# A change to a kernel

A Trainium2 kernel in raw Bass. Each change is traced through the code before it is run; then its result is given, and at the end why.

## The inputs

From the reference program:

~~~python
kernel_name = 'mk_xattn_ffn_d1_seqx_r2_272f84'
~~~

The reference program's inputs, by name, type and shape:

~~~text
x: float32 [2, 1024, 2048]
ctx_4096: float32 [2, 2048, 2048]
L0_xattn_x1_scale: float32 [1]
L0_xattn_x1_zp: float32 [1]
L0_xattn_x2_scale: float32 [1]
L0_xattn_x2_zp: float32 [1]
L0_ffn_W_base: float32 [2048, 2048]
L0_ffn_b_base: float32 [2048]
L0_ffn_W_router: float32 [8, 2048]
L0_ffn_lora_A: float32 [8, 16, 2048]
L0_ffn_lora_B: float32 [8, 2048, 16]
~~~

## The kernel

This version passes the check below. Parts that the changes do not touch are left out, as marked.

~~~python
import concourse.bass as bass
from concourse import mybir
from contextlib import ExitStack
FP32 = mybir.dt.float32
FP16 = mybir.dt.float16
I32 = mybir.dt.int32
U8 = mybir.dt.uint8
ALU = mybir.AluOpType
ACT = mybir.ActivationFunctionType
AX = mybir.AxisListType
P = 128
BATCH = 2
TOKENS = 1024
D = 2048
KT = D // P
JT = D // P
CH = 512
NC = TOKENS // CH
W3 = 342
NCH = 3
QW = NCH * W3
WIDTH = [W3, W3, TOKENS - 2 * W3]
NEED = [3, 6, 8]
RING = 4
NQ = 3
TT = TOKENS // P
E, R = 8, 16
AR = E * R + E
# ... lines 29 to 33 left out
HALF = KT // 2
PAIRS = KT // 2
STEPS = BATCH * JT
GROUPS = [[0, 1, 2]] + [[n] for n in range(3, JT)] + [[JT, JT + 1]] + [[n] for n in range(JT + 2, STEPS)]
ORDER = [(n, c) for c in range(NCH) for n in range(3)]
# ... lines 39 to 50 stand in the diff
HOLES = 4
W_SLOTS = 10
PLAIN = NC * JT
DIFF_AT = [2, 3, 4, 6, 7, 8, 10, 11]
FIRST_MADE = {12: (0, 1), 13: (2, 3), 14: (4,), 15: (5, 6)}
# ... lines 56 to 62 left out
def xattn_ffn(nc, x, xT, ctx, s1, z1, s2, z2, w_t, w_n, bias, ar, b_t, outT):
    es = ExitStack()
    with es:
# ... lines 66 to 71 left out
        def place(name, shape, dtype, offset):
            return nc.alloc_sbuf_tensor_at(name, shape, dtype, offset=offset)
        def small(name, shape, dtype=FP32):
# ... lines 75 to 77 left out
            return place(name, shape, dtype, take(name, n * (2 if dtype == FP16 else 4)))
        XB = [take(f"xb{b}", JT * 2 * TOKENS * 2) for b in range(BATCH)]
        Q = take("q", KT * QW * 2)
        C = take("c", 2 * KT * P * 4)
        CR = take("cr", NQ * KT * P * 2)
        CU = take("cu", KT * P)
        ACC = take("acc", TOKENS * 4)
        XT = take("xt", 3 * TOKENS * 4)
        x2p = [place(f"x2p{b}", [P, JT, 2, TOKENS], FP16, XB[b]) for b in range(BATCH)]
        q1T = [place("q1T0", [P, KT, QW], FP16, XB[1]), place("q1T1", [P, KT, QW], FP16, Q)]
        ROW_AT = [XB[0], XB[1] + KT * QW * 2]
        ROW_SLOTS = [7, 2]
        rows = [[place(f"rows{b}_{s}", [P, D], FP32, ROW_AT[b] + s * D * 4) for s in range(ROW_SLOTS[b])] for b in range(BATCH)]
        q1u = [[place(f"q1u{b}_{s}", [P, D], U8, ROW_AT[b] + ROW_SLOTS[b] * D * 4 + s * D) for s in range(2)] for b in range(BATCH)]
# ... lines 92 to 98 stand in the diff
        ar_p = [small(f"ar_p{s}", [P, KT, AR1], FP16) for s in range(2)]
        w_p = [[place(f"w_p{s}_{h}", [P, KT, P], FP16, Q + (2 * s + h) * KT * P * 2) for h in range(2)] for s in range(2)]
        w_f = [place(f"w_f{s}", [P, HALF, P], FP32, Q + 4 * KT * P * 2 + s * HALF * P * 4) for s in range(2)]
        w_r = [place("w_r0", [P, D // 2], FP32, Q + 4 * KT * P * 2 + 2 * HALF * P * 4), place("w_r1", [P, D // 2], FP32, at["ar_p0"])]
        gt = place("gt", [P, TT, E, E], FP32, C)
        eq = place("eq", [P, TT, E, E], FP32, C + CH * 4)
        h_wide = place("h_wide", [P, P], FP32, C + CH * 4)
        cent = place("cent", [P, TT, E, R], FP32, C + 2 * CH * 4)
        natT = place("natT", [3 * TT, BATCH, P], FP32, C + 4 * CH * 4)
        logit = place("logit", [P, TT, E], FP32, C + 4 * CH * 4 + BATCH * P * 4)
        rank = place("rank", [P, TT, E], FP32, C + 4 * CH * 4 + BATCH * P * 4 + TT * E * 4)
        ex = place("ex", [P, TT, E], FP32, C + 4 * CH * 4 + BATCH * P * 4 + 2 * TT * E * 4)
        xd = [place(f"xd{s}", [P, TOKENS], FP32, C + s * TOKENS * 4) for s in range(2)]
        xd_p = [place(f"xd_p{s}", [P, 2, TOKENS], FP16, C + (2 + s) * TOKENS * 4) for s in range(2)]
        w_q = [place(f"w_q{s}", [P, 2, CH], FP32, C + s * 2 * CH * 4) for s in range(4)]
        rstdB = place("rstdB", [P, TOKENS], FP32, CR)
        meanB = place("meanB", [P, TOKENS], FP32, CR + TOKENS * 4)
        shiftB = place("shiftB", [P, TOKENS], FP32, CR + 2 * TOKENS * 4)
        HW_AT = [CU, XT]
        hwT = [[place(f"hwT{b}_{h}", [P, TOKENS], FP16, HW_AT[b] + h * TOKENS * 2) for h in range(2)] for b in range(BATCH)]
        TAIL = CU + 2 * TOKENS * 2
        b_f = [place(f"b_f{s}", [P, P], FP32, TAIL + s * P * 4) for s in range(2)]
        b_p = [[place(f"b_p{s}_{h}", [P, P], FP16, TAIL + 2 * P * 4 + (2 * s + h) * P * 2) for h in range(2)] for s in range(2)]
        U_AT = [Q + 7 * CH * 8, Q + 7 * CH * 8 + CH * 4, XT + 2 * CH * 4, XT + 3 * CH * 4]
        u = [place(f"u{s}", [P, CH], FP32, U_AT[s]) for s in range(4)]
        sq = [place(f"sq{s}", [P, CH], FP32, XT + (4 + s) * CH * 4) for s in range(2)]
        SLOT_AT = [Q + n * CH * 8 for n in (6, 4, 5, 0, 1, 2)]
        w_slot = [place(f"w_slot{s}", [P, 2, 2, CH], FP16, SLOT_AT[s]) for s in range(W_SLOTS - HOLES)]
        p1c = place("p1c", [P, CH], FP32, Q + 3 * CH * 8)
        u2 = place("u2", [P, CH], FP32, Q + 3 * CH * 8 + CH * 4)
        u3 = place("u3", [P, CH], FP32, CU)
        ct = place("ct", [P, CH], FP32, CU + CH * 4)
# ... lines 131 to 134 left out
        stats = [small(f"stats{s}", [P, 4, 6]) for s in range(2)]
# ... lines 136 to 165 left out
        S1, Z1, S2, Z2 = pc(0), pc(1), pc(2), pc(3)
        IS1, IS2, C1, C2, D1, D2 = pc(4), pc(5), pc(6), pc(7), pc(8), pc(9)
        RC1, RC2, LO1, HI1, LO2, HI2 = pc(10), pc(11), pc(12), pc(13), pc(14), pc(15)
# ... lines 169 to 173 left out
        pair = [es.enter_context(nc.psum_tensor(f"pair{i}", [P, 2 * CH], FP32)) for i in range(4)]
        bank = [pair[i // 2][:, (i % 2) * CH:(i % 2 + 1) * CH] for i in range(8)]
        scratch = nc.dram_tensor("scratch", [8, P], FP32, kind="Internal").ap()
        x_kept = nc.dram_tensor("x_kept", [JT, P, TOKENS], FP32, kind="Internal").ap()
        xd_kept = nc.dram_tensor("xd_kept", [JT, P, 2, TOKENS], FP16, kind="Internal").ap()
        nat_rows = nc.dram_tensor("nat_rows", [BATCH, 3, TOKENS], FP32, kind="Internal").ap()
        def sem(name):
            return es.enter_context(nc.semaphore(name))
# ... lines 182 to 185 left out
        par_step = sem("par_step")
        half_landed = sem("half_landed")
        const_ready = sem("const_ready")
        ones_set = sem("ones_set")
        rows_landed = [[sem(f"rows_landed{b}_{s}") for s in range(ROW_SLOTS[b])] for b in range(BATCH)]
        ln_stat = sem("ln_stat")
# ... lines 192 to 196 left out
        q1_turned = sem("q1_turned")
        q1T_copied = sem("q1T_copied")
        bound_step = sem("bound_step")
        bound_wide = sem("bound_wide")
        bound_turned = sem("bound_turned")
# ... lines 202 to 208 stand in the diff
        x_stored = [sem(f"x_stored{s}") for s in range(3)]
        y_ready = sem("y_ready")
        y_taken = sem("y_taken")
        hi_done = sem("hi_done")
        sq_done = sem("sq_done")
# ... lines 214 to 307 left out
        def w_of(i, p, part):
            s = (PRODUCTS * i + p) % W_SLOTS
            if s < HOLES:
                return x2p[1][:, 2 * s:2 * s + 2, part, CH:TOKENS]
            return w_slot[s - HOLES][:, part, :, :]
        first, second = slice(0, CH), slice(CH, TOKENS)
# ... lines 314 to 325 left out
            h, c = QUARTERS[q]
            return 1, i + UNITS * h, c
        OUTS = PLAIN + 4 * UNITS
        LAST = [slice(h * CH // 2, (h + 1) * CH // 2) for h in range(2)]
# ... lines 330 to 335 stand in the diff
            def load_rows(T):
                b = T // TT
                s, use = T % ROW_SLOTS[b], (T % TT) // ROW_SLOTS[b]
                if use:
                    sp.wait_ge(q1_bytes, T - ROW_SLOTS[b] + 1)
                if T == 0:
                    sp.dma_start(rows[b][s][:, 0:D // 2], x[T, :, 0:D // 2]).then_inc(half_landed, 16)
                    sp.dma_start(rows[b][s][:, D // 2:D], x[T, :, D // 2:D]).then_inc(rows_landed[b][s], 16)
                    return
                sp.dma_start(rows[b][s][:, :], x[T, :, :]).then_inc(rows_landed[b][s], 16)
            def load_ctx(n):
                if n >= 2:
                    sp.wait_ge(ctx_bytes, n - 1)
                sp.dma_start(ctx_f[n % 2][:, :], ctx[n // JT, n % JT, :, :, :].rearrange("p k n -> p (k n)")).then_inc(ctx_landed[n % 2], 16)
            def load_xt(n):
# ... lines 351 to 356 left out
                sp.dma_start(xt[n % 3][:, :], xT[j * P:(j + 1) * P, b * TOKENS:(b + 1) * TOKENS]).then_inc(xt_landed[n % 3], 16)
            load_rows(0)
            load_rows(1)
            load_rows(2)
            load_ctx(0)
            load_rows(3)
            load_rows(4)
            load_ctx(1)
            load_rows(5)
            load_rows(6)
            load_ctx(2)
            load_rows(7)
# ... lines 369 to 371 left out
            load_xt(2)
            load_rows(TT)
            load_rows(TT + 1)
            sp.dma_start(bias_s[:, :], bias).then_inc(par_landed, 16)
# ... lines 376 to 381 stand in the diff
                    load_ctx(n + 3)
                if n in LOAD_AT:
                    load_rows(LOAD_AT[n])
                if n == JT - 1:
# ... lines 386 to 406 left out
            def rows_in(b, c):
# ... lines 408 to 410 left out
                t = slice(c * CH, (c + 1) * CH) if b else slice(0, TOKENS)
                for m, dst in enumerate((rstdB, meanB, shiftB)):
                    sp.dma_start(dst[:, t], nat_rows[b, m:m + 1, t].to_broadcast([P, t.stop - t.start])).then_inc(spread_landed[b + c], 16)
            def load_x(m):
                b, j, c = out_at(m)
                sp.wait_ge(stored[m % 4], 16 * (m // 4))
                sp.dma_start(u[m % 4][:, :], x_kept[j, :, c * CH:(c + 1) * CH]).then_inc(xr_landed[m % 4], 16)
            def store(m):
                b, j, c = out_at(m)
                sp.wait_ge(u_ready, m + 1)
                sp.dma_start(outT[j * P:(j + 1) * P, b * TOKENS + c * CH:b * TOKENS + (c + 1) * CH], u[m % 4][:, :]).then_inc(stored[m % 4], 16)
# ... lines 422 to 465 left out
            sp.wait_ge(y_ready, len(ORDER))
# ... lines 467 to 475 left out
            for n in range(STEPS - 3, STEPS):
                sp.wait_ge(x_stored[n % 3], 16 * kept(n))
            sp.wait_ge(lo_done, STEPS)
            sp.wait_ge(acc_done, STEPS)
# ... lines 480 to 492 left out
            for j in range(1, JT):
                if j in DIFF_AT:
                    load_xd(DIFF_AT.index(j))
# ... lines 496 to 514 left out
                if j in DIFF_AT:
                    store_xd(DIFF_AT.index(j))
# ... lines 517 to 545 left out
            for h in range(2):
                sp.wait_ge(last_ready[h], 1)
                t0 = b * TOKENS + c * CH
# ... lines 549 to 552 left out
        def _(act):
            A = nc.scalar
# ... lines 555 to 557 left out
            A.activation(colt[:, 0:1], onesF[:, :], ACT.Sqrt)
            def ln_std_of(g):
                t0, w = LN_GROUPS[g]
                act.wait_ge(ln_var, g + 1)
                A.activation(std1[:, t0:t0 + w], lnt[g % 2][:, 0, 0:w], ACT.Sqrt).then_inc(ln_std, 1)
            def ln_bytes_of(T):
                b = T // TT
                g, m = LN_OF[T]
                act.wait_ge(ln_scale, g + 1)
                if T % TT >= 2:
                    act.wait_ge(q1_turned, T - 1)
                A.activation(q1u[b][T % 2][:, :].rearrange("p (m k e) -> p m e k", e=2, k=P),
                             rows[b][T % ROW_SLOTS[b]][:, :].rearrange("p (m e k) -> p m e k", e=2, k=P), ACT.Identity,
                             bias=lnt[g % 2][:, 5, m:m + 1], scale=lnt[g % 2][:, 4, m:m + 1]).then_inc(q1_bytes, 1)
            def ln_copy(T):
                b, t = T // TT, T % TT
                act.wait_ge(q1_turned, T + 1)
# ... lines 575 to 585 stand in the diff
                A.activation(xt[n % 3][:, :], xt[n % 3][:, :], ACT.Identity, bias=colt[:, n % 2:n % 2 + 1]).then_inc(col_added, 1)
            def hi_of(n):
                b, j = n // JT, n % JT
                act.wait_ge(col_added, n + 1)
                if j == 0:
                    act.wait_ge(xscale_ready, b + 1)
                A.activation(x2p[b][:, j, 0, :], xt[n % 3][:, :], ACT.Copy, scale=xs[:, b, 0:1]).then_inc(hi_done, 1)
                if b:
                    act.dma_start(x_kept[j, :, :], xt[n % 3][:, :]).then_inc(x_stored[n % 3], 16)
            def sq_of(n):
                if n >= 1:
                    act.wait_ge(acc_done, n)
                A.activation(pair[2][:, :], xt[n % 3][:, :], ACT.Square).then_inc(sq_done, 1)
# ... lines 599 to 641 stand in the diff
                    ln_copy(BYTES_AT[n - 1])
                if n == JT + 7:
                    act.wait_ge(ar_scaled, 1)
                    A.activation(ar_p[0][:, :, 0:AR], ar_f[:, :, :], ACT.Copy, scale=asc[:, 0:1]).then_inc(ar_hi, 1)
            def w_sums(j):
                if j >= 2:
                    act.wait_ge(w_bound, j - 1)
                for s in range(2):
                    act.wait_ge(wr_landed[s], 16 * (j + 1))
                    r = w_row(j, s)
                    A.activation(r[:, :], r[:, :], ACT.Copy, accum_out=wst[:, j % 2, s, 1:2]).then_inc(w_copied, 1)
                    act.wait_ge(w_copied, 2 * j + s + 1)
                    A.activation(r[:, :], r[:, :], ACT.Abs, accum_out=wst[:, j % 2, s, 0:1]).then_inc(w_summed, 1)
            def w_high(j):
# ... lines 656 to 658 left out
                for s in range(2):
                    act.wait_ge(wf_landed[s], 16 * (j + 1))
                    A.activation(w_p[j % 2][0][:, s * HALF:(s + 1) * HALF, :], w_f[s][:, :, :], ACT.Copy,
                                 scale=wsc[:, j, 0, 0:1]).then_inc(w_hi, 1)
            def lora_of(m):
# ... lines 664 to 674 left out
                A.activation(sq[m % 2][:, :], lora_bank(m)[:, :], ACT.Copy, scale=by).then_inc(lora_taken, 1)
            def xd_high(k):
# ... lines 677 to 679 left out
                for s in range(2):
                    A.activation(xd_p[s][:, 0, :], xd[s][:, :], ACT.Copy, scale=xsT[:, 0:1]).then_inc(xd_hi, 1)
            def s_high(i, k):
# ... lines 683 to 685 left out
                if k in SUMS:
                    act.wait_ge(wq_sum, 4 * i + SUMS.index(k) + 1)
# ... lines 688 to 698 left out
                A.activation(w_of(i, p, 0), w_q[s][:, :, :], ACT.Copy, scale=usc[:, i % 2, (3 if by == 4 else 2):(4 if by == 4 else 3)]).then_inc(s_hi, 1)
            def p1_copy(i):
# ... lines 701 to 703 left out
                A.activation(p1c[:, :], product_bank(i, 0)[:, :], ACT.Copy).then_inc(p1_copied, 1)
            w_sums(0)
            w_high(0)
            for b in range(BATCH):
                act.wait_ge(nat_step, 4 * b + 3)
                A.activation(nv[:, b, 2, :], nv[:, b, 1, :], ACT.Sqrt).then_inc(nat_std, 1)
                act.wait_ge(route_step, 14 * b + 10)
                A.activation(ex[:, :, :], logit[:, :, :], ACT.Exp).then_inc(route_exp, 1)
                act.wait_ge(nat_turned, b + 1)
                A.activation(natT[:, b, :], nat_bank(b)[0:3 * TT, 0:P], ACT.Copy).then_inc(nat_copied, 1)
# ... lines 714 to 717 left out
            for n in range(STEPS - 3, STEPS):
# ... lines 719 to 721 left out
            for j in range(1, JT):
# ... lines 723 to 728 left out
                if j in DIFF_AT:
                    xd_high(DIFF_AT.index(j))
# ... lines 731 to 753 left out
        def _(dve):
            V = nc.vector
            def ln_stats_of(T):
                b, s = T // TT, T % 2
                g, m = LN_OF[T]
                t0, w = LN_GROUPS[g]
                row = rows[b][T % ROW_SLOTS[b]]
                if T:
                    dve.wait_ge(rows_landed[b][T % ROW_SLOTS[b]], 16 * ((T % TT) // ROW_SLOTS[b] + 1))
                    for q in range(4):
                        ins = V.bn_stats(stats[s][:, q, :], row[:, q * 512:(q + 1) * 512])
                    ins.then_inc(ln_stat, 1)
                dve.wait_ge(ln_stat, 2 * T + 1)
                V.bn_aggr(mv[g % 2][:, m, :], stats[s][:, :, :].rearrange("p a m -> p (a m)")).then_inc(ln_stat, 1)
                if m < w - 1:
                    return
                if g >= 2:
                    dve.wait_ge(q1_bytes, LN_GROUPS[g - 1][0])
                dve.wait_ge(ln_stat, 2 * T + 2)
                V.tensor_copy(mean1[:, t0:t0 + w], mv[g % 2][:, 0:w, 0])
                V.tensor_scalar(lnt[g % 2][:, 0, 0:w], mv[g % 2][:, 0:w, 1], EPS, None, ALU.add).then_inc(ln_var, 1)
            def ln_scale_of(g):
                t0, w = LN_GROUPS[g]
                n = lnt[g % 2]
                dve.wait_ge(ln_std, g + 1)
                V.reciprocal(n[:, 1, 0:w], std1[:, t0:t0 + w]).then_inc(ln_newton, 1)
                dve.wait_ge(ln_newton, 4 * g + 1)
                V.scalar_tensor_tensor(n[:, 2, 0:w], n[:, 1, 0:w], -0.5, n[:, 1, 0:w], ALU.mult, ALU.mult).then_inc(ln_newton, 1)
                dve.wait_ge(ln_newton, 4 * g + 2)
                V.tensor_tensor(n[:, 2, 0:w], n[:, 2, 0:w], n[:, 0, 0:w], ALU.mult).then_inc(ln_newton, 1)
                dve.wait_ge(ln_newton, 4 * g + 3)
                V.scalar_tensor_tensor(n[:, 3, 0:w], n[:, 2, 0:w], 1.5, n[:, 1, 0:w], ALU.add, ALU.mult).then_inc(ln_newton, 1)
                dve.wait_ge(ln_newton, 4 * g + 4)
                V.tensor_scalar(n[:, 4, 0:w], n[:, 3, 0:w], IS1, None, ALU.mult)
                V.scalar_tensor_tensor(n[:, 6, 0:w], n[:, 3, 0:w], NIS1, mv[g % 2][:, 0:w, 0], ALU.mult, ALU.mult).then_inc(ln_shift, 1)
                dve.wait_ge(ln_shift, g + 1)
                V.tensor_scalar(n[:, 5, 0:w], n[:, 6, 0:w], Z1, None, ALU.add).then_inc(ln_scale, 1)
            def bound(b):
# ... lines 792 to 795 left out
                V.scalar_tensor_tensor(bnd[:, :], std1[:, b * TT:(b + 1) * TT], SQRT_D, bnd[:, :], ALU.mult, ALU.add).then_inc(bound_step, 1)
# ... lines 797 to 799 left out
                V.tensor_scalar(red[:, 1:2], red[:, 0:1], YB, 1e-30, ALU.add, ALU.max).then_inc(bound_step, 1)
# ... lines 801 to 809 left out
                V.tensor_scalar(xs[:, b, 1:2], red[:, 2:3], 2.0 ** -14, None, ALU.mult).then_inc(nat_prev, 1)
                dve.wait_ge(nat_prev, b + 1)
                V.tensor_scalar(xs[:, b, 0:1], red[:, 3:4], 2.0 ** 14, None, ALU.mult).then_inc(xscale_ready, 1)
            def ctx_ready_of(n):
# ... lines 814 to 820 stand in the diff
                if c == 0:
                    dve.wait_ge(xt_landed[n % 3], 16 * (n // 3 + 1))
                else:
                    dve.wait_ge(y_taken, POS[n, c - 1] + 1)
                if c == NCH - 1:
                    if n >= 2:
                        dve.wait_ge(col_added, n - 1)
                    V.tensor_scalar(colt[:, n % 2:n % 2 + 1], bank[at % RING][:, WIDTH[c]:WIDTH[c] + 1], ND1S, None, ALU.mult).then_inc(col_ready, 1)
                t = slice(c * W3, c * W3 + WIDTH[c])
                V.scalar_tensor_tensor(xt[n % 3][:, t], bank[at % RING][:, 0:WIDTH[c]], S12, xt[n % 3][:, t], ALU.mult, ALU.add).then_inc(y_taken, 1)
# ... lines 831 to 835 left out
            def acc_of(n):
# ... lines 837 to 840 left out
                        dve.wait_ge(stat_ready, b)
                    V.tensor_copy(acc[:, :], pair[2][:, :]).then_inc(acc_done, 1)
                else:
                    dve.wait_ge(acc_done, n)
# ... lines 845 to 856 stand in the diff
            V.reciprocal(IS1, S1)
# ... lines 858 to 867 stand in the diff
            V.tensor_scalar(C1, C1, 0.0, 255.0, ALU.max, ALU.min)
            V.tensor_scalar(C2, C2, 0.0, 255.0, ALU.max, ALU.min).then_inc(par_step, 1)
            dve.wait_ge(par_step, 2)
            ln_scale_of(0)
            V.tensor_scalar(LO1, C1, -1.0, None, ALU.mult)
            V.tensor_scalar(LO2, C2, -1.0, None, ALU.mult).then_inc(par_step, 1)
            dve.wait_ge(const_ready, 2)
            V.tensor_copy(ident16[:, :], identF[:, :]).then_inc(par_step, 1)
            ln_stats_of(1)
            ln_stats_of(2)
            for b in range(BATCH):
                V.memset(q1T[b][:, :, TOKENS:QW], 1.0)
            ln_scale_of(1)
            V.tensor_tensor(S12, S1, S2, ALU.mult)
            V.tensor_tensor(D1, Z1, C1, ALU.subtract)
            V.tensor_tensor(D2, Z2, C2, ALU.subtract)
            V.scalar_tensor_tensor(T0, Z1, -1.0, Z1, ALU.mult, ALU.max)
            V.scalar_tensor_tensor(T1, Z2, -1.0, Z2, ALU.mult, ALU.max).then_inc(par_step, 1)
            dve.wait_ge(par_step, 5)
            V.tensor_tensor(ND1S, D1, S12, ALU.mult)
            V.tensor_tensor(ND2S, D2, S12, ALU.mult)
            V.tensor_scalar(T1, T1, 255.0, None, ALU.add)
            V.tensor_tensor(T2, D1, D2, ALU.mult).then_inc(par_step, 1)
            dve.wait_ge(par_step, 6)
            V.tensor_scalar(ND1S, ND1S, -1.0, None, ALU.mult)
            V.tensor_scalar(ND2S, ND2S, -1.0, None, ALU.mult)
            V.scalar_tensor_tensor(T0, T0, 255.0, T1, ALU.add, ALU.mult)
            V.tensor_scalar(DDS, T2, S12, float(D), ALU.mult, ALU.mult).then_inc(par_step, 1)
            dve.wait_ge(par_step, 7)
            V.tensor_scalar(T0, T0, S12, float(D), ALU.mult, ALU.mult).then_inc(par_step, 1)
            dve.wait_ge(par_step, 8)
            V.scalar_tensor_tensor(YB, T0, -1.0, T0, ALU.mult, ALU.max).then_inc(par_step, 1)
            dve.wait_ge(par_step, 9)
            ctx_ready_of(0)
# ... lines 902 to 908 stand in the diff
            take_y(1, 0)
# ... lines 910 to 918 stand in the diff
                dve.wait_ge(ar_landed, 16)
                V.tensor_reduce(red[:, 0:1], ar_f[:, :, :], AX.XY, ALU.max, apply_absolute_value=True).then_inc(ar_max, 1)
                dve.wait_ge(ar_max, 1)
                V.tensor_scalar(red[:, 1:2], red[:, 0:1], 1e-30, None, ALU.max).then_inc(ar_max, 1)
# ... lines 923 to 931 left out
                V.tensor_scalar(asc[:, 1:2], red[:, 2:3], 2.0 ** -14, None, ALU.mult).then_inc(ar_max, 1)
                dve.wait_ge(ar_max, 5)
                V.tensor_scalar(asc[:, 0:1], red[:, 3:4], 2.0 ** 14, None, ALU.mult).then_inc(ar_scaled, 1)
            def ar_low():
# ... lines 936 to 969 stand in the diff
                    ln_scale_of(SCALE_AT[n])
                lo_of(n - 1)
                if n == JT:
                    take_y(n + 1, 0)
                else:
                    take_y(n, 1)
                acc_of(n - 1)
                if n == JT:
                    take_y(n, 1)
                else:
                    take_y(n, 2)
                if n in STATS_AT:
                    ln_stats_of(STATS_AT[n])
# ... lines 983 to 990 left out
            lo_of(STEPS - 1)
            acc_of(STEPS - 1)
            def w_bound_of(j):
# ... lines 994 to 998 left out
                V.tensor_scalar(wsum[:, j:j + 1], w[:, 0, 1:2], w[:, 1, 1:2], -1.0, ALU.add, ALU.mult)
                V.tensor_scalar(w_max[:, 0:1], w[:, 0, 0:1], w[:, 1, 0:1], 1e-30, ALU.add, ALU.max)
# ... lines 1001 to 1035 left out
            def natural(b):
                g = slice(b * TT, (b + 1) * TT)
# ... lines 1038 to 1044 left out
                V.tensor_scalar(nv[:, b, VE, :], nat[:, 1, g], 1.0 / D, EPS, ALU.mult, ALU.add).then_inc(nat_step, 1)
# ... lines 1046 to 1057 left out
                V.tensor_scalar(nv[:, b, MR, :], nv[:, b, MR, :], -0.5, 1.5, ALU.mult, ALU.add).then_inc(route_step, 1)
# ... lines 1059 to 1063 left out
                V.tensor_scalar(nv[:, b, SH, :], nat[:, 0, g], ND2S, DDS, ALU.mult, ALU.add)
# ... lines 1065 to 1068 left out
            def route(b):
                w = 14 * b
                for t in range(TT):
# ... lines 1072 to 1074 left out
                    V.scalar_tensor_tensor(cent[:, t, :, :].rearrange("p e r -> p (e r)"), asum[:, 0:E * R],
                                           nv[:, b, NSM, t:t + 1], h[:, 0:E * R], ALU.mult, ALU.add)
# ... lines 1077 to 1102 left out
                V.tensor_reduce(tile1[:, 0, :], ex[:, :, :], AX.X, ALU.add).then_inc(route_step, 1)
# ... lines 1104 to 1110 left out
                for t in range(TT):
                    ins = V.tensor_tensor(cent[:, t, :, :], cent[:, t, :, :], ex[:, t, :].unsqueeze(2).to_broadcast([P, E, R]), ALU.mult)
                ins.then_inc(hw_ready, 1)
# ... lines 1114 to 1160 left out
            def out_base(m):
# ... lines 1162 to 1166 left out
                if b == 0:
# ... lines 1168 to 1170 left out
                    V.scalar_tensor_tensor(o[:, :], meanB[:, t], wsum[:, j:j + 1], shiftB[:, t], ALU.mult, ALU.add).then_inc(u_step, 1)
                    dve.wait_ge(u_step, v + 1)
                    V.scalar_tensor_tensor(o[:, :], x2p[0][:, j, 1, t], xs[:, 0, 1:2], o[:, :], ALU.mult, ALU.add).then_inc(u_step, 1)
                    dve.wait_ge(u_step, v + 2)
                    V.scalar_tensor_tensor(o[:, :], x2p[0][:, j, 0, t], xs[:, 0, 1:2], o[:, :], ALU.mult, ALU.add).then_inc(u_step, 1)
                else:
                    dve.wait_ge(xr_landed[m % 4], 16 * ((m - PLAIN) // 4 + 1))
                    v = 3 * PLAIN + 2 * (m - PLAIN)
                    V.scalar_tensor_tensor(o[:, :], meanB[:, t], wsum[:, j:j + 1], o[:, :], ALU.mult, ALU.add).then_inc(u_step, 1)
                    dve.wait_ge(u_step, v + 1)
                    V.tensor_tensor(o[:, :], o[:, :], shiftB[:, t], ALU.add).then_inc(u_step, 1)
            def out_end(m, src, by):
# ... lines 1183 to 1186 left out
                V.scalar_tensor_tensor(s[:, :], src[:, :], by, s[:, :], ALU.mult, ALU.add).then_inc(g_taken, 1)
# ... lines 1188 to 1191 left out
                V.scalar_tensor_tensor(o[:, :], s[:, :], bias_s[:, j:j + 1], o[:, :], ALU.add, ALU.add).then_inc(u_ready, 1)
# ... lines 1193 to 1196 left out
            def xd_of(k):
                dve.wait_ge(xd_landed, 32 * (k + 1))
                V.tensor_tensor(xd[1][:, CH:TOKENS], xd[1][:, CH:TOKENS], xd[0][:, CH:TOKENS], ALU.subtract).then_inc(xd_step, 1)
                dve.wait_ge(xd_step, 3 * k + 1)
                V.tensor_tensor(xd[0][:, CH:TOKENS], xd[0][:, CH:TOKENS], xd[0][:, 0:CH], ALU.subtract).then_inc(xd_step, 1)
                dve.wait_ge(xd_step, 3 * k + 2)
                V.tensor_tensor(xd[0][:, 0:CH], xd[1][:, CH:TOKENS], xd[0][:, 0:CH], ALU.add).then_inc(xd_step, 1)
                dve.wait_ge(xd_step, 3 * k + 3)
                V.tensor_tensor(xd[1][:, 0:CH], xd[1][:, 0:CH], xd[0][:, 0:CH], ALU.subtract).then_inc(xd_ready, 1)
# ... lines 1206 to 1219 left out
            def quarter_sum(i, k):
# ... lines 1221 to 1228 left out
                if at == 0:
                    ins = V.tensor_tensor(w_q[2][:, :, :], w_q[2][:, :, :], w_q[3][:, :, :], ALU.add)
                elif at == 1:
                    ins = V.tensor_tensor(w_q[2][:, :, :], w_q[2][:, :, :], w_q[0][:, :, :], ALU.subtract)
                elif at == 2:
                    ins = V.tensor_tensor(w_q[0][:, :, :], w_q[3][:, :, :], w_q[2][:, :, :], ALU.subtract)
                else:
                    ins = V.tensor_tensor(w_q[1][:, :, :], w_q[1][:, :, :], w_q[2][:, :, :], ALU.subtract)
                ins.then_inc(wq_sum, 1)
# ... lines 1238 to 1246 left out
            def b2_of(i):
                dve.wait_ge(g_ready, PLAIN + 4 * i)
                for s in range(2):
# ... lines 1250 to 1254 left out
                    ins = V.tensor_tensor(lsc2[:, i % 2, s:s + 1], wsc[:, j, 1, 1:2], hsc[:, 1, 1:2], ALU.mult)
                ins.then_inc(lsc2_ready, 1)
            def take(i, k):
# ... lines 1258 to 1263 left out
                if k in QUARTER_AT:
                    dve.wait_ge(g_taken, PLAIN + 4 * i + QUARTER_AT.index(k))
                V.tensor_tensor(dst[:, :], one[:, :], product_bank(i, p)[:, :], ALU.add).then_inc(c_taken, 1)
# ... lines 1267 to 1273 left out
            def last_unit():
# ... lines 1275 to 1277 left out
                t = slice(c * CH, (c + 1) * CH)
# ... lines 1279 to 1290 left out
                V.scalar_tensor_tensor(s[:, :], u3[:, :], by, s[:, :], ALU.mult, ALU.add).then_inc(last_step, 1)
# ... lines 1292 to 1295 left out
                V.scalar_tensor_tensor(o[:, :], s[:, :], bias_s[:, j:j + 1], o[:, :], ALU.add, ALU.add).then_inc(last_step, 1)
# ... lines 1297 to 1300 left out
                for h in range(2):
                    t = slice(c * CH + LAST[h].start, c * CH + LAST[h].stop)
# ... lines 1303 to 1305 left out
                    V.tensor_tensor(o[:, LAST[h]], o[:, LAST[h]], s[:, LAST[h]], ALU.add).then_inc(last_ready[h], 1)
            w_bound_of(2)
            plain_out(0)
            for j in range(1, JT):
# ... lines 1310 to 1317 left out
                if j in DIFF_AT:
                    xd_of(DIFF_AT.index(j))
                plain_out(2 * j)
                if j in DIFF_AT:
                    xd_low(DIFF_AT.index(j))
# ... lines 1323 to 1352 left out
        def _(pool):
            G = nc.gpsimd
            G.memset(identF[:, :], 1.0).then_inc(pool_step, 1)
            pool.wait_ge(pool_step, 1)
            G.affine_select(out=identF[:, :], in_=identF[:, :], pattern=[[-1, P]], compare_op=ALU.is_equal, fill=0.0,
                            base=0, channel_multiplier=1).then_inc(const_ready, 1)
            G.memset(lower[:, :, :], 1.0).then_inc(pool_step, 1)
# ... lines 1360 to 1365 stand in the diff
                pool.dma_start(scratch[row:row + a, :].rearrange("r p -> (r p)").rearrange("(p a) -> p a", a=a), src).then_inc(out_sem, 16)
                pool.wait_ge(out_sem, count)
                pool.dma_start(spread[:, 0:a * P], scratch[row:row + a, :].rearrange("r p -> (r p)").rearrange("(o q) -> o q", o=1).to_broadcast([P, a * P])).then_inc(in_sem, 16)
            for j in range(JT):
                roundtrip(w_max[:, :], w_bound, j + 1, 4, w_out, w_in, 16 * (j + 1))
        @block.tensor
        def _(pe):
            M = nc.tensor
            pe.wait_ge(const_ready, 1)
            pe.wait_ge(par_wide, 1)
            for i in range(4):
                ins = M.transpose(bank[0][:, i:i + 1], acc[0:1, i * P:(i + 1) * P], identF[0:1, 0:1])
            ins.then_inc(par_turned, 1)
            pe.wait_ge(par_step, 4)
            def turn(T):
# ... lines 1381 to 1385 left out
                for m in range(PAIRS):
                    ins = M.transpose(dst[:, m * P:(m + 1) * P], q1w[b][T % 2][:, m * P:(m + 1) * P], ident16[:, :])
                ins.then_inc(q1_turned, 1)
            def row_sum(T):
                b, t = T // TT, T % TT
                pe.wait_ge(q1T_copied, T + 1)
                for k in range(KT):
                    ins = M.matmul(bank[7][:, T:T + 1], q1T[b][:, k, t * P:(t + 1) * P], ones16[:, 0:1], start=(k == 0), stop=(k == KT - 1))
                return ins
# ... lines 1395 to 1401 stand in the diff
                for k in range(KT):
                    ins = M.matmul(bank[at % RING][:, 0:W3], ctx_q[n % NQ][:, k, :], q1T[b][:, k, c * W3:(c + 1) * W3],
                                   start=(k == 0), stop=(k == KT - 1))
                ins.then_inc(y_ready, 1)
            def stat_sums(b):
                pe.wait_ge(acc_done, (b + 1) * JT)
                for t in range(TT):
                    g = BATCH * TT + b * TT + t
                    ins = M.matmul(bank[7][:, g:g + 1], acc[:, t * P:(t + 1) * P], onesF[:, 0:1], start=True, stop=True)
                ins.then_inc(stat_ready, 1)
            def lora_sums():
                pe.wait_ge(ar_lo, 1)
                for h in range(2):
                    for k in range(KT):
                        ins = M.matmul(bank[7][:, 64:64 + AR], ones16[:, :], ar_p[h][:, k, 0:AR], start=(h == 0 and k == 0), stop=(h == 1 and k == KT - 1))
                ins.then_inc(asum_ready, 1)
# ... lines 1418 to 1425 left out
            chunk(0, 0)
            turn(3)
            row_sum(2)
            chunk(1, 0)
            turn(4)
            row_sum(3)
            chunk(2, 0)
# ... lines 1433 to 1436 left out
            chunk(0, 1)
# ... lines 1438 to 1440 left out
            chunk(1, 1)
            chunk(2, 1)
            row_sum(7)
            pe.wait_ge(par_step, 5)
            chunk(0, 2)
            turn(TT)
            chunk(1, 2)
            chunk(2, 2)
            for n in range(3, STEPS):
                if n == JT:
                    chunk(n, 0)
                    chunk(n + 1, 0)
                    chunk(n, 1)
                    continue
                if n == JT + 1:
                    chunk(n, 1)
                    pe.wait_ge(q1T_copied, ROWS)
                    turn_bound(1)
                    stat_sums(0)
                    chunk(n - 1, 2)
                    chunk(n, 2)
# ... lines 1462 to 1471 stand in the diff
                    lora_sums()
                chunk(n, 2)
                if n - 2 in BYTES_AT:
                    T = BYTES_AT[n - 2]
# ... lines 1476 to 1480 left out
            def turn_h(b):
                pe.wait_ge(hw_ready, b + 1)
                for c in range(NC):
                    for q in range(4):
                        ins = M.transpose(h_turned_bank(b, c)[:, q * P:(q + 1) * P], cent[:, 4 * c + q, :, :].rearrange("p e r -> p (e r)"), identF[:, :])
                    ins.then_inc(h_turned, 1)
# ... lines 1487 to 1491 left out
            def h_products(b):
                for t in range(TT):
# ... lines 1494 to 1501 left out
                    if b == 0 and t == 3:
                        pe.wait_ge(y_taken, len(ORDER))
                        pe.wait_ge(col_ready, STEPS)
                    for q, (xh, ah) in enumerate(((0, 0), (1, 0), (0, 1))):
                        for k in range(KT):
                            ins = M.matmul(h_tile(b, t), x2p[b][:, k, xh, t * P:(t + 1) * P], ar_p[ah][:, k, :],
                                           start=(k == 0 and q == 0), stop=(k == KT - 1 and q == 2))
                    ins.then_inc(h_ready, 1)
            h_products(0)
            pe.wait_ge(lo_done, STEPS)
            h_products(1)
            def lora(m, s, b, t):
                for q, (bh, hh) in enumerate(((0, 0), (0, 1), (1, 0))):
                    ins = M.matmul(lora_bank(m)[:, :], b_p[s][bh][:, :], hwT[b][hh][:, t], start=(q == 0), stop=(q == 2))
                ins.then_inc(g_ready, 1)
            def plain_tile(m):
                b, j, c = out_at(m)
                t = slice(c * CH, (c + 1) * CH)
# ... lines 1520 to 1532 left out
                for k in range(KT):
                    for q, (wh, xh) in enumerate(((0, 0), (0, 1), (1, 0))):
                        M.matmul(base_bank(m)[:, :], w_p[j % 2][wh][:, k, :], x2p[0][:, k, xh, t], start=(k == 0 and q == 0), stop=(k == KT - 1 and q == 2))
# ... lines 1536 to 1542 left out
            def multiply(i, p):
                pe.wait_ge(s_lo, PRODUCTS * i + MADE_AT[p] + 1)
                if i == 0 and p in XD_AT:
                    pe.wait_ge(xd_back[XD_AT.index(p)], 32)
# ... lines 1547 to 1553 left out
                for k in range(HALF):
                    for q, (wh, xh) in enumerate(((0, 0), (0, 1), (1, 0))):
                        ins = M.matmul(product_bank(i, p)[:, :], w_of(i, p, wh)[:, k // 4, (k % 4) * P:(k % 4 + 1) * P], x_of(p, k, xh),
                                       start=(k == 0 and q == 0), stop=(k == HALF - 1 and q == 2))
                ins.then_inc(product, 1)
            def multiply_last():
# ... lines 1560 to 1562 left out
                for h in range(2):
                    for k in range(HALF):
                        for q, (wh, xh) in enumerate(((0, 0), (0, 1), (1, 0))):
                            ins = M.matmul(bank[LAST_BANK[h]][:, LAST[h]], w_of(i, p, wh)[:, k // 4, (k % 4) * P:(k % 4 + 1) * P], x_of(p, k, xh)[:, LAST[h]],
                                           start=(k == 0 and q == 0), stop=(k == HALF - 1 and q == 2))
                    ins.then_inc(last_half[h], 1)
# ... lines 1569 to 1630 left out
~~~

## The check

Each version is built for the chip and then run in the instruction-level simulator with its race detector on. The run must end, and the outputs must be finite and agree with the reference within bounds. A version can fail by a data race, a semaphore race, a deadlock, NaN or inf, wrong values, a read of memory that it has not written, or a refusal by the build. The simulator fills memory that was never written with NaN and refuses most reads of bytes that still belong to an earlier tile.

## Change 1, to the kernel above

~~~diff
--- before.py
+++ after.py
@@ -39,12 +39,15 @@
 ORDER += [(n, c) for g in GROUPS[1:] for c in range(NCH) for n in g]
 POS = {nc_: i for i, nc_ in enumerate(ORDER)}
 ROWS = BATCH * TT
-LN_GROUPS = [(0, 1), (1, 2), (3, 2), (5, 2), (7, 1), (8, 2), (10, 2), (12, 2), (14, 2)]
+LN_GROUPS = [(0, 1), (1, 2), (3, 2), (5, 2), (7, 2), (9, 1), (10, 2), (12, 2), (14, 2)]
 LN_OF = {t0 + m: (g, m) for g, (t0, w) in enumerate(LN_GROUPS) for m in range(w)}
-STATS_AT = {2: 10, 3: 11, 6: 12, 7: 13, 10: 14, 11: 15}
-BYTES_AT = {3: 10, 4: 11, 7: 12, 8: 13, 11: 14, 12: 15}
+STATS_AT = {3: 11, 6: 12, 7: 13, 9: 14, 11: 15}
 SCALE_AT = {4: 6, 8: 7, 12: 8}
-LOAD_AT = {3: 11, 6: 12, 7: 13, 10: 14, 11: 15}
+STD_AT = {3: 6, 7: 7, 11: 8}
+BYTES_AT = {3: 10, 5: 11, 7: 12, 9: 13, 11: 14, 13: 15}
+LOAD_AT = {6: 12, 8: 13, 10: 14, 12: 15}
+ON_ACT = [1] + list(range(5, STEPS, 2))
+ON_DVE = [n for n in range(STEPS) if n not in ON_ACT]
 EXPONENT = 0x7F800000
 UNITS = JT // 2
 PRODUCTS = 7
@@ -92,7 +95,7 @@
         q1w = [[place(f"q1w{b}_{s}", [P, D // 2], FP16, ROW_AT[b] + ROW_SLOTS[b] * D * 4 + s * D) for s in range(2)] for b in range(BATCH)]
         ar_f = place("ar_f", [P, KT, AR], FP32, ROW_AT[1] + 2 * D * 4 + 2 * D)
         ctx_f = [place(f"ctx_f{s}", [P, KT * P], FP32, C + s * KT * P * 4) for s in range(2)]
-        ctx_u = place("ctx_u", [P, KT * P], U8, CU)
+        ctx_u = [place("ctx_u0", [P, KT * P], U8, CU), place("ctx_u1", [P, KT * P], U8, XB[1] + JT * 2 * TOKENS * 2 - KT * P)]
         ctx_q = [place(f"ctx_q{s}", [P, KT, P], FP16, CR + s * KT * P * 2) for s in range(NQ)]
         xt = [place(f"xt{s}", [P, TOKENS], FP32, XT + s * TOKENS * 4) for s in range(3)]
         acc = place("acc", [P, TOKENS], FP32, ACC)
@@ -202,7 +205,8 @@
         xscale_ready = sem("xscale_ready")
         ctx_landed = [sem(f"ctx_landed{s}") for s in range(2)]
         ctx_bytes = sem("ctx_bytes")
-        ctx_ready = sem("ctx_ready")
+        ctx_ready_act = sem("ctx_ready_act")
+        ctx_ready_dve = sem("ctx_ready_dve")
         col_ready = sem("col_ready")
         col_added = sem("col_added")
         xt_landed = [sem(f"xt_landed{s}") for s in range(3)]
@@ -330,6 +334,11 @@
         LAST_BANK = [2, 3]
         def kept(n):
             return len([m for m in range(JT, n + 1) if m % 3 == n % 3])
+        def wait_ctx(engine, n):
+            if n in ON_ACT:
+                engine.wait_ge(ctx_ready_act, ON_ACT.index(n) + 1)
+            else:
+                engine.wait_ge(ctx_ready_dve, ON_DVE.index(n) + 1)
         block = es.enter_context(nc.Block())
         @block.sync
         def _(sp):
@@ -376,6 +385,7 @@
             load_ctx(4)
             load_ctx(5)
             load_rows(TT + 2)
+            load_rows(TT + 3)
             for n in range(3, STEPS):
                 load_xt(n)
                 if n + 3 < STEPS:
@@ -575,11 +585,11 @@
                 A.activation(q1T[b][:, :, t * P:(t + 1) * P].rearrange("p (m e) t -> p m e t", e=2),
                              bank[6].bitcast(U8).rearrange("p (m t e) -> p m e t", m=PAIRS, e=2),
                              ACT.Identity, bias=LO1).then_inc(q1T_copied, 1)
-            def ctx_bytes_of(n):
-                act.wait_ge(ctx_landed[n % 2], 16 * (n // 2 + 1))
-                if n >= 1:
-                    act.wait_ge(ctx_ready, n)
-                A.activation(ctx_u[:, :], ctx_f[n % 2][:, :], ACT.Identity, bias=Z2, scale=IS2).then_inc(ctx_bytes, 1)
+            def ctx_act_of(n):
+                act.wait_ge(ctx_bytes, n + 1)
+                if n >= NQ:
+                    act.wait_ge(y_ready, POS[n - NQ, NCH - 1] + 1)
+                A.activation(ctx_q[n % NQ][:, :, :].rearrange("p k n -> p (k n)"), ctx_u[n % 2][:, :], ACT.Identity, bias=LO2).then_inc(ctx_ready_act, 1)
             def col_add_of(n):
                 act.wait_ge(col_ready, n + 1)
                 act.wait_ge(y_taken, POS[n, NCH - 1] + 1)
@@ -599,43 +609,39 @@
             ln_std_of(0)
             ln_bytes_of(0)
             act.wait_ge(par_step, 4)
-            ctx_bytes_of(0)
             ln_std_of(1)
             ln_copy(0)
             ln_bytes_of(1)
             ln_bytes_of(2)
             ln_copy(1)
-            ctx_bytes_of(1)
+            ctx_act_of(1)
             ln_std_of(2)
             ln_copy(2)
             ln_bytes_of(3)
             ln_bytes_of(4)
             ln_copy(3)
             ln_std_of(3)
-            ctx_bytes_of(2)
             ln_copy(4)
             ln_bytes_of(5)
-            ln_std_of(4)
             ln_bytes_of(6)
             ln_copy(5)
+            ln_std_of(4)
             ln_bytes_of(7)
             ln_copy(6)
-            ctx_bytes_of(3)
+            ln_bytes_of(TT)
+            ln_copy(7)
             ln_std_of(5)
-            ln_copy(7)
-            ln_bytes_of(TT)
+            ln_bytes_of(TT + 1)
             for n in range(STEPS):
                 col_add_of(n)
                 hi_of(n)
-                if n + 1 in SCALE_AT:
-                    ln_std_of(SCALE_AT[n + 1])
+                if n in STD_AT:
+                    ln_std_of(STD_AT[n])
                 sq_of(n)
-                if n + 4 < STEPS:
-                    ctx_bytes_of(n + 4)
+                if n + 3 in ON_ACT:
+                    ctx_act_of(n + 3)
                 if n in (0, 1):
                     ln_copy(TT + n)
-                if n == 0:
-                    ln_bytes_of(TT + 1)
                 if n in BYTES_AT:
                     ln_bytes_of(BYTES_AT[n])
                 if n - 1 in BYTES_AT:
@@ -814,7 +820,7 @@
                 dve.wait_ge(ctx_bytes, n + 1)
                 if n >= NQ:
                     dve.wait_ge(y_ready, POS[n - NQ, NCH - 1] + 1)
-                V.tensor_scalar(ctx_q[n % NQ][:, :, :].rearrange("p k n -> p (k n)"), ctx_u[:, :], LO2, None, ALU.add).then_inc(ctx_ready, 1)
+                V.tensor_scalar(ctx_q[n % NQ][:, :, :].rearrange("p k n -> p (k n)"), ctx_u[n % 2][:, :], LO2, None, ALU.add).then_inc(ctx_ready_dve, 1)
             def take_y(n, c):
                 at = POS[n, c]
                 dve.wait_ge(y_ready, at + 1)
@@ -845,12 +851,16 @@
                     V.tensor_tensor(acc[:, :], acc[:, :], pair[2][:, :], ALU.add).then_inc(acc_done, 1)
             V.memset(onesF[:, :], 1.0)
             V.memset(ones16[:, :], 1.0).then_inc(ones_set, 1)
+            dve.wait_ge(half_landed, 16)
+            for q in range(2):
+                V.bn_stats(stats[0][:, q, :], rows[0][0][:, q * 512:(q + 1) * 512])
             dve.wait_ge(par_landed, 16 * 4)
             V.tensor_copy(acc[0:1, 0:4 * P].rearrange("p (a b) -> p a b", a=4),
                           acc[0:1, 4 * P:4 * P + 4].unsqueeze(2).to_broadcast([1, 4, P])).then_inc(par_wide, 1)
-            dve.wait_ge(half_landed, 16)
-            for q in range(2):
-                V.bn_stats(stats[0][:, q, :], rows[0][0][:, q * 512:(q + 1) * 512])
+            dve.wait_ge(rows_landed[0][0], 16)
+            for q in range(2, 4):
+                ins = V.bn_stats(stats[0][:, q, :], rows[0][0][:, q * 512:(q + 1) * 512])
+            ins.then_inc(ln_stat, 1)
             dve.wait_ge(par_turned, 1)
             V.tensor_copy(par[:, 0:4], bank[0][:, 0:4]).then_inc(par_copied, 1)
             dve.wait_ge(par_copied, 1)
@@ -858,10 +868,6 @@
             V.reciprocal(IS2, S2)
             V.tensor_scalar(C1, Z1, ROUND, ROUND, ALU.add, ALU.subtract)
             V.tensor_scalar(C2, Z2, ROUND, ROUND, ALU.add, ALU.subtract).then_inc(par_step, 1)
-            dve.wait_ge(rows_landed[0][0], 16)
-            for q in range(2, 4):
-                ins = V.bn_stats(stats[0][:, q, :], rows[0][0][:, q * 512:(q + 1) * 512])
-            ins.then_inc(ln_stat, 1)
             ln_stats_of(0)
             dve.wait_ge(par_step, 1)
             V.tensor_scalar(NIS1, IS1, -1.0, None, ALU.mult)
@@ -902,7 +908,6 @@
             ln_stats_of(3)
             ln_stats_of(4)
             ln_scale_of(2)
-            ctx_ready_of(1)
             ln_stats_of(5)
             ln_stats_of(6)
             take_y(0, 0)
@@ -910,9 +915,10 @@
             ln_scale_of(3)
             ctx_ready_of(2)
             ln_stats_of(7)
+            ln_stats_of(TT)
+            take_y(2, 0)
             ln_scale_of(4)
             bound(0)
-            take_y(2, 0)
             def ar_bound():
                 V.memset(ar_p[0][:, :, AR:AR1], 1.0)
                 V.memset(ar_p[1][:, :, AR:AR1], 0.0)
@@ -936,34 +942,32 @@
                 dve.wait_ge(ar_hi, 1)
                 V.scalar_tensor_tensor(ar_p[1][:, :, 0:AR], ar_f[:, :, :], asc[:, 0:1],
                                        ar_p[0][:, :, 0:AR], ALU.mult, ALU.subtract).then_inc(ar_lo, 1)
-            ln_stats_of(TT)
             ln_stats_of(TT + 1)
             take_y(0, 1)
             xscale(0)
             take_y(1, 1)
-            ctx_ready_of(3)
-            ln_scale_of(5)
             take_y(2, 1)
             take_y(0, 2)
+            ctx_ready_of(3)
+            ln_stats_of(TT + 2)
             take_y(1, 2)
             lo_of(0)
             take_y(2, 2)
+            ln_scale_of(5)
             acc_of(0)
             ctx_ready_of(4)
             lo_of(1)
             acc_of(1)
-            ln_stats_of(STATS_AT[2])
             for n in range(3, STEPS):
                 if n == JT + 1:
                     take_y(n, 1)
                     xscale(1)
                     take_y(n - 1, 2)
-                    ctx_ready_of(n + 2)
                     take_y(n, 2)
                     lo_of(n - 1)
                     acc_of(n - 1)
                     continue
-                if n + 2 < STEPS:
+                if n + 2 in ON_DVE:
                     ctx_ready_of(n + 2)
                 take_y(n, 0)
                 if n in SCALE_AT:
@@ -1360,6 +1364,17 @@
             pool.wait_ge(pool_step, 2)
             G.affine_select(out=lower[:, :, :], in_=lower[:, :, :], pattern=[[1, E], [-1, E]], compare_op=ALU.is_gt, fill=0.0,
                             base=0, channel_multiplier=0).then_inc(const_ready, 1)
+            def ctx_bytes_of(n):
+                pool.wait_ge(ctx_landed[n % 2], 16 * (n // 2 + 1))
+                if n >= 2:
+                    wait_ctx(pool, n - 2)
+                for q in range(4):
+                    c = slice(q * CH, (q + 1) * CH)
+                    ins = G.tensor_scalar(ctx_u[n % 2][:, c], ctx_f[n % 2][:, c], IS2, Z2, ALU.mult, ALU.add)
+                ins.then_inc(ctx_bytes, 1)
+            pool.wait_ge(par_step, 1)
+            for n in range(STEPS):
+                ctx_bytes_of(n)
             def roundtrip(src, done, value, row, out_sem, in_sem, count):
                 a = src.shape[1]
                 pool.wait_ge(done, value)
@@ -1395,7 +1410,7 @@
             def chunk(n, c):
                 b, at = n // JT, POS[n, c]
                 if c == 0:
-                    pe.wait_ge(ctx_ready, n + 1)
+                    wait_ctx(pe, n)
                 pe.wait_ge(q1T_copied, b * TT + NEED[c])
                 if at >= RING:
                     pe.wait_ge(y_taken, at - RING + 1)
@@ -1462,10 +1477,10 @@
                     row_sum(ROWS - 1)
                     continue
                 chunk(n, 0)
-                chunk(n, 1)
                 if n == 3:
                     row_sum(TT)
                     turn(TT + 1)
+                chunk(n, 1)
                 if n == JT + 5:
                     turn_bound(2)
                 if n == JT + 10:
~~~

### Trace

1. The hunks in order.
 - Constants: `LN_GROUPS` becomes (7,2),(9,1); `STATS_AT`, `BYTES_AT`, `LOAD_AT` are rescheduled; `STD_AT`, `ON_ACT`, `ON_DVE` are new.
 - `ctx_u` becomes two U8 buffers, at CU and at the end of XB[1].
 - `ctx_ready` splits into `ctx_ready_act` and `ctx_ready_dve`; `wait_ctx` picks one.
 - SP gains `load_rows(TT + 3)` before the loop.
 - ACT: `ctx_bytes_of` leaves, `ctx_act_of` arrives, and `ln_bytes_of(TT)`, `ln_std_of(5)` and `ln_bytes_of(TT + 1)` are reordered ahead of the n loop.
 - DVE: `ctx_ready_of` reads `ctx_u[n % 2]`; row 0 statistics move earlier; `ctx_ready_of(1)` goes; `ln_stats_of(TT)`, `ctx_ready_of(3)`, `ln_stats_of(TT + 2)` and `ln_scale_of(5)` move.
 - Pool makes the ctx bytes.
 - PE uses `wait_ctx`; `row_sum(TT)` and `turn(TT + 1)` move ahead of `chunk(3, 1)`.

2. Space of `ctx_u1`. x2p[1] is 16*2*1024*2 = 65536 bytes, so `ctx_u1` is XB[1]+63488..65536. q1T0 takes 16*1026*2 = 32832; two rows reach 49216; q1u reaches 53312; `ar_f` (16*136*4 = 8704) reaches 62016. None meets 63488. The bytes are x2p[1][:,15,1,:], the low half of n=31. Could that low half be written before ACT reads byte buffer 31? Low 31 follows the last `take_y` of 31 in DVE's queue, that take waits on `y_ready`, and PE's chunk (31,0) waited on `ctx_ready_act`. The order holds.

3. Semaphore indices. ON_ACT = 1,5,7,...,31. ACT calls 1, then `n + 3 in ON_ACT`: n=2 gives 5, n=14 gives 17, n=28 gives 31. ON_DVE = 0,2,3,4,6,...,30. DVE calls 0,2,3,4, then n=4 gives 6, n=16 gives 18, n=28 gives 30. At n=17 the removed call would have been 19, which ACT makes at n=16. Each list is produced once and in its own order, so `index + 1` is the right count.

4. Byte buffer and ctx_f reuse. Pool at n=2 waits `ctx_ready_dve` >= 1, at n=3 `ctx_ready_act` >= 1, at n=31 the count of 29. SP's `load_ctx(n)` waits `ctx_bytes` >= n-1, so slot n%2 was read for n-2. Four Pool slices carry one increment on the last: each core does its share in queue order, as the Trainium skill's GPSIMD Engine Reference describes, and completion of the last needs all eight cores. No slice reads another's output. The operands are SBUF, legal for Pool. `par_step` >= 1 follows IS2 and Z2 on DVE.

5. ctx_q reuse. `ctx_act_of(5)` waits `y_ready` >= POS[2,2]+1 = 9, which is the last reader of slot 2. For 19 it waits POS[16,2]+1. PE issues (16,2) within its n=17 branch, before needing 19. This closes.

6. LN groups, by number: g0 is row 0, g1 rows 1-2, g2 rows 3-4, g3 rows 5-6, g4 rows 7-8, g5 row 9, g6 rows 10-11. ACT's `ln_bytes_of(T)` waits `ln_scale` >= g+1. For T=8 this is 5; for T=9 it is 6. `ln_scale_of(4)` sits after `take_y(2, 0)` on DVE. Does anything stop it? `ln_stats_of(8)` waits `q1_bytes` >= LN_GROUPS[3][0] = 5, given by rows 0..4, and ACT's `ln_std_of(4)` waits `ln_var` >= 5, given by those statistics. It proceeds.

7. Row 9. DVE's `ln_stats_of(9)` has m=0 and w=1, so it continues, waits `q1_bytes` >= 7 (rows 0..6) and raises `ln_var` to 6. ACT's `ln_std_of(5)` runs. ACT then reaches `ln_bytes_of(TT + 1)` with `act.wait_ge(ln_scale, 6)`. Only `ln_scale_of(5)` gives the sixth increment. Which DVE instructions stand before it? After the change: `take_y(0, 1)`, `xscale(0)`, `take_y(1, 1)`, `take_y(2, 1)`, `take_y(0, 2)`, `ctx_ready_of(3)`, `ln_stats_of(TT + 2)`, `take_y(1, 2)`, `lo_of(0)`, `take_y(2, 2)`, then `ln_scale_of(5)`.

8. Test of those. `ln_stats_of(10)` needs `rows_landed[1][0]` >= 32; SP's `load_rows(10)` waits `q1_bytes` >= 9, met by row 8. It returns after aggregation since m=0 < 1. `load_rows(11)` needs `q1_bytes` >= 10, which is row 9 and blocked, and SP sits on it before its loop. `ctx_ready_of(3)` needs `ctx_bytes` >= 4: ctx 3 is requested ahead of that point, or within the left-out lines 369 to 371.

9. `lo_of(0)`. Its body is in left-out lines 831 to 835. The printed names show its role: `hi_of` writes `x2p[b][:, j, 0, :]` and increments `hi_done`, and `lo_of` yields the remainder in half 1, counted by `lo_done`, as `ar_low` subtracts `ar_p[0]` after `ar_hi`. A remainder needs high half 0, so it must follow `hi_done` >= 1. Who gives that? `hi_of(0)` is in ACT's `for n in range(STEPS)` loop at n=0, behind `ln_bytes_of(TT + 1)` in the same queue. Formerly the latter came after `hi_of(0)` under `if n == 0`, and `ln_scale_of(5)` stood ahead of `lo_of(0)`.

10. The circle: ACT waits `ln_scale` = 6 with 5 present; DVE must finish `lo_of(0)` before the sixth; `lo_of(0)` waits `hi_done` = 1; `hi_of(0)` is behind ACT's wait. A wait holds every later instruction of its queue, and no timing changes this. The hidden wait is inferred from the data dependence; without it the passing version would have raced on x2p.

11. Remaining places. PE's moved `turn(TT + 1)` at n=3 waits for row 9 bytes before `chunk(3, 1)`; it inherits the block but adds no separate circle on printed lines. Row 0 statistics before the par waits write only `stats[0]`, with their landing waits kept.

12. Weighing. Buffers and split counters hold. The ACT/DVE circle at row 9 is met on every schedule and early, so the forecast is that the version stops in a deadlock; the only reservation is the unprinted body of `lo_of`.

Verdict before the run: it deadlocks (chance of passing: 5 in 100).

### Result

The version deadlocked.

~~~text
DeadlockException: Deadlock detected!
simulate(): machine quiescent with 39 timeline(s) still parked — deadlock:
  core 0 I-206: parked on SemWait { wait: SyncWait { sync_type: semaphore, id: 122, ant_name: Some("q1_bytes"), wait_mode: sem_ge_imm, wait_value: Some(10), wait_reg: None }, receive_overhead_ns: 0 }
  core 0 I-2346: parked on SemWait { wait: SyncWait { sync_type: semaphore, id: 144, ant_name: Some("hi_done"), wait_mode: sem_ge_imm, wait_value: Some(1), wait_reg: None }, receive_overhead_ns: 7 }
  core 0 I-5134: parked on SemWait { wait: SyncWait { sync_type: semaphore, id: 129, ant_name: Some("ctx_landed0"), wait_mode: sem_ge_imm, wait_value: Some(64), wait_reg: None }, receive_overhead_ns: 8 }
  core 0 I-5771: parked on SemWait { wait: SyncWait { sync_type: semaphore, id: 124, ant_name: Some("q1T_copied"), wait_mode: sem_ge_imm, wait_value: Some(9), wait_reg: None }, receive_overhead_ns: 29 }
[cut]
~~~

## Trying a fix

Steps 7 to 10 found this fault. I-206 waits for `q1_bytes` 10, the count that row 9 brings, and I-2346 waits for `hi_done` 1. The moved `ln_scale_of(5)` must run before `lo_of(0)`, which lets ACT keep its new order.

~~~diff
--- before.py
+++ after.py
@@ -952,7 +952,7 @@
             ln_stats_of(TT + 2)
             take_y(1, 2)
+            ln_scale_of(5)
             lo_of(0)
             take_y(2, 2)
-            ln_scale_of(5)
             acc_of(0)
             ctx_ready_of(4)
~~~

`take_y(0, 2)` implies that `ln_copy(7)` is done, so `ln_std_of(5)` needs only the statistics of row 9, already issued. The sixth `ln_scale` then frees row 9, `hi_of(0)` and `lo_of(0)`. No buffer moves; `lnt[1]` is free after seven `q1_bytes`. The risk is a later circle in the new load, statistics and byte schedule, whose printed waits close, or a race in left-out lines that the early stop hid. A pass is likely. Chance of passing: 82 in 100.

The patched version passed the check.

The pass confirms the forecast: one moved call cures the circle without a new wait. The patched version was not run on a chip. The cause's "must run before `lo_of(0)`" holds only while ACT keeps its new order; putting `ln_bytes_of(TT + 1)` after `hi_of(0)` would also open this circle. The patch gives up only the late place of `ln_scale_of(5)`. The other hunks passed together, none tested alone.

## Why change 1 failed

The deciding rule comes from the code: of two in-order queues, each waits for an increment queued behind the other's wait. The Trainium skill's architecture page describes separate instruction streams joined only by semaphores, so a chip would hang too (not run). Before the change only DVE's order kept the two apart, with the sixth `ln_scale` ahead of `lo_of(0)`. Row 8 was then in group 5, so ACT already waited for that count in `ln_bytes_of(TT)`, ahead of `hi_of(0)`.

The trace in hindsight. The forecast was right, and steps 7 to 10 decided it. Step 9 rested on the left-out body of `lo_of` and inferred its wait; the message's `hi_done` with value 1 bears that wait out. Step 8 passed over `take_y(2, 2)`, which also stood ahead of `ln_scale_of(5)`: its printed `dve.wait_ge(col_added, n - 1)` needs `col_add_of(0)`, queued on ACT behind `ln_bytes_of(TT + 1)`. So step 12 was wrong to make the body of `lo_of` a reservation: this wait closes a circle whatever that body holds. The patch puts `ln_scale_of(5)` ahead of both waits. Step 8 left the request for ctx 3 partly to left-out lines; Pool waiting for ctx 6 shows that contexts 0 to 5 landed. Step 11 spoke of `turn(TT + 1)`, while the message fits `row_sum(TT)` just before it. That wait is downstream of the same circle, and the patched version keeps the order and passes. Steps 2 to 6 found no fault, and the patched version passes with the parts they examined unchanged.

To carry over. When a producer or a consumer call moves on its engine queue, or the group that they count is resized, take the consumer's new count (here `ln_scale` >= 6). Then list every wait ahead of the increment that supplies it, and check that none needs work queued behind the consumer.
